# A fifth chunk kept on chip: int16 levels overlaid with bf16 operands, folding in three pieces, and a re-planned second-pass slot schedule

A Trainium2 kernel in raw Bass, reviewed for correctness before it was run.

## The reference

~~~python
import numpy as np
import jax
import jax.numpy as jnp
def _softmax(x, axis=-1):
    return jax.nn.softmax(x, axis=axis)
def _gelu(x):
    return jax.nn.gelu(x, approximate=True)
def _silu(x):
    return jax.nn.silu(x)
def _sigmoid(x):
    return jax.nn.sigmoid(x)
def _layernorm(x, axis=-1, eps=1e-5):
    m = jnp.mean(x, axis=axis, keepdims=True)
    v = jnp.var(x, axis=axis, keepdims=True)
    return (x - m) / jnp.sqrt(v + eps)
def _scatter_add(tgt, idx, src, axis=0):
    return tgt.at[idx].add(src)
def _segment_sum(src, seg, n):
    return jax.ops.segment_sum(src, seg, n)
kernel_name = 'mk_conv_preact_d1_conv_nchw64_bc1bca'
def setup_inputs(seed: int = 0):
    np.random.seed(seed)
    _w = jnp.asarray
    def _rec_inputs():
        import jax
        import jax.numpy as jnp
        _gk = jax.random.key(seed)
        x = -7.109e-05 + 0.9999 * jax.random.normal(jax.random.fold_in(_gk, 1), (16, 64, 256, 256), jnp.float32)
        return x
    x = _rec_inputs()
    def _L0_conv_setup():
        import jax, jax.numpy as jnp
        import numpy as np
        EPS = 1e-08
        QMAX = 127.0
        def _act_quant(x):
            xc = jnp.clip(x, -8.0, 8.0)
            s = jnp.maximum(jnp.max(jnp.abs(jax.lax.stop_gradient(xc))), EPS) / QMAX
            x_int = jnp.clip(jnp.round(xc / s), -QMAX, QMAX)
            return xc + jax.lax.stop_gradient(x_int * s - xc)
        def _weight_quant(w):
            s = jnp.maximum(jnp.mean(jnp.abs(w), axis=(1, 2, 3), keepdims=True), EPS)
            w_q = jnp.clip(jnp.round(w / s), -1.0, 1.0)
            return w + jax.lax.stop_gradient(w_q * s - w)
        key = jax.random.key(seed)
        k1, k2 = jax.random.split(key)
        x = jax.random.normal(k1, (16, 64, 256, 256), dtype=jnp.float32)
        w = jax.random.normal(k2, (64, 64, 1, 1), dtype=jnp.float32) * np.sqrt(2.0 / 64.0)
        return {'x': x, 'weight': w}
    _L0_conv_all = _L0_conv_setup()
    _L0_conv_in = {k: v for k, v in _L0_conv_all.items() if k in ('weight', )}
    del _L0_conv_all
    return {
        "x": x,
        "L0_conv_weight": _L0_conv_in["weight"],
    }
def reference(x, L0_conv_weight):
    import jax
    import jax.numpy as jnp
    def _L0_conv_ref(x, weight):
        import jax, jax.numpy as jnp
        import numpy as np
        EPS = 1e-08
        QMAX = 127.0
        def _act_quant(x):
            xc = jnp.clip(x, -8.0, 8.0)
            s = jnp.maximum(jnp.max(jnp.abs(jax.lax.stop_gradient(xc))), EPS) / QMAX
            x_int = jnp.clip(jnp.round(xc / s), -QMAX, QMAX)
            return xc + jax.lax.stop_gradient(x_int * s - xc)
        def _weight_quant(w):
            s = jnp.maximum(jnp.mean(jnp.abs(w), axis=(1, 2, 3), keepdims=True), EPS)
            w_q = jnp.clip(jnp.round(w / s), -1.0, 1.0)
            return w + jax.lax.stop_gradient(w_q * s - w)
        xq = _act_quant(x)
        wq = _weight_quant(weight)
        return jax.lax.conv_general_dilated(xq, wq, window_strides=(1, 1), padding=((0, 0), (0, 0)), lhs_dilation=(1, 1), rhs_dilation=(1, 1), dimension_numbers=('NCHW', 'OIHW', 'NCHW'), feature_group_count=1)
    def _gn(v, G=32, eps=1e-5):
        B_, C_, H_, W_ = v.shape
        g = v.reshape(B_, G, C_ // G, H_, W_)
        m = jnp.mean(g, axis=(2, 3, 4), keepdims=True)
        s = jnp.var(g, axis=(2, 3, 4), keepdims=True)
        return ((g - m) / jnp.sqrt(s + eps)).reshape(v.shape)
    def _ln_c(v, eps=1e-6):
        m = jnp.mean(v, axis=1, keepdims=True)
        s = jnp.var(v, axis=1, keepdims=True)
        return (v - m) / jnp.sqrt(s + eps)
    def _ln_t(v, eps=1e-5):
        m = jnp.mean(v, axis=-1, keepdims=True)
        s = jnp.var(v, axis=-1, keepdims=True)
        return (v - m) / jnp.sqrt(s + eps)
    def _to_tokens(v):
        B_, C_, H_, W_ = v.shape
        return v.reshape(B_, C_, H_ * W_).transpose(0, 2, 1)
    def _from_tokens(t, like):
        B_, C_, H_, W_ = like.shape
        return t.transpose(0, 2, 1).reshape(B_, C_, H_, W_)
    x = x + _L0_conv_ref(_gn(x), L0_conv_weight)
    return x
_drawn_inputs = setup_inputs
def setup_inputs(seed=0):
    import zlib
    import numpy as np
    out = dict(_drawn_inputs(seed))
    spreads = {}
    factors = {}
    for name, (base, spread) in spreads.items():
        noise = np.random.default_rng([zlib.crc32(name.encode()), seed]).standard_normal(out[name].shape)
        drawn = base * np.exp(spread * noise) if base else spread * noise
        out[name] = jnp.asarray(drawn.astype(out[name].dtype))
    for name, factor in factors.items():
        out[name] = (out[name] * factor).astype(out[name].dtype)
    return out
~~~

## The kernel before

This version passed the check below.

~~~python
from contextlib import ExitStack
import concourse.bass as bass
from concourse import mybir
ALU = mybir.AluOpType
ACT = mybir.ActivationFunctionType
AX_X = mybir.AxisListType.X
F32 = mybir.dt.float32
BF16 = mybir.dt.bfloat16
P = 128
COLS = 4096
HALF = COLS // 2
KEPT = 4
RING1 = 7
RING2 = 8
SLOTS = RING1 + KEPT
TURN = 2 * RING1
PRE = 8
BANK = 512
GROUPS_NORM = 32
GN_EPS = 1e-5
QUANT_EPS = 1e-8
QMAX = 127.0
CLIP = 8.0
ROUND = 1.5 * 2**23
FOLD = 3 * BANK
PLAIN = COLS - 2 * FOLD
def preact_quant_conv_kernel(nc: bass.Bass, x: bass.AP, weight: bass.AP, out: bass.AP):
    B, C, H, W = x.shape
    PIX = H * W
    CO = weight.shape[0]
    assert CO == C and 2 * C == P
    group_size = C // GROUPS_NORM * PIX
    TILES = B
    TC = C * PIX // (P * COLS)
    CHUNKS = TILES * TC
    N1 = CHUNKS - TC
    REST = TC - KEPT
    USES = REST + N1
    TURNS = (N1 - PRE) // TURN
    SHIFT = (-(USES - RING1)) % RING1
    EARLY = SLOTS + KEPT
    GC = P // (group_size // COLS)
    BLOCK1 = P // GC
    BLOCK2 = BLOCK1 // TC
    OWN = P // TC
    assert GC == 4 and BLOCK1 == 32 and BLOCK2 == 4 and OWN == GC * BLOCK2
    assert PRE + TURNS * TURN == N1 and TURNS * HALF == KEPT * COLS
    assert TC < EARLY <= 2 * TC and TC == RING2 and REST <= RING1
    flat = x.rearrange("b c h w -> (b c h w)")
    x_chunks = flat.rearrange("(k p f) -> k p f", p=P, f=COLS)
    x_rows = flat.rearrange("(t p c f) -> t c p f", p=P, c=TC, f=COLS)
    out_rows = out.rearrange("b c h w -> (b c h w)").rearrange("(t p c f) -> t c p f", p=P, c=TC, f=COLS)
    w_rows = weight.rearrange("o i a b -> o (i a b)")
    with ExitStack() as ctx:
        def sb(name, shape, dt=F32):
            return ctx.enter_context(nc.sbuf_tensor(name, shape, dt))
        def sem(name):
            return ctx.enter_context(nc.semaphore(name))
        ring = sb("ring", [P, SLOTS, COLS])
        halves = ring[:, :, :].rearrange("p s (h f) -> p (s h) f", h=2)
        levels = sb("levels", [P, 2, HALF])
        ints = sb("ints", [P, 2, HALF], BF16)
        folded = [levels[:, 0, 0:FOLD], ints[:, :, :].rearrange("p h f -> p (h f)").bitcast(F32)[:, 0:FOLD]]
        pair_junk = ints[:, 1, :]
        first_sums = sb("first_sums", [P, TC])
        first_sum = sb("first_sum", [P, 1])
        first_sq_sums = sb("first_sq_sums", [P, REST + TURNS])
        first_sq_maxs = sb("first_sq_maxs", [P, REST + TURNS])
        group_stats = sb("group_stats", [P, 2, N1 + 1])
        square_sums = sb("square_sums", [P, N1 + 1])
        square_maxs = sb("square_maxs", [P, N1 + 1])
        largest = sb("largest", [P, 1])
        peak = sb("peak", [1, 2])
        amax = sb("amax", [P, 8])
        row_stats = sb("row_stats", [P, 2, TILES])
        act_affine = sb("act_affine", [P, 2, TILES])
        tile_affine = sb("tile_affine", [P, 2, 2, 1])
        out_scale = sb("out_scale", [P, 1])
        w_small = sb("w_small", [P, 4])
        w_lhsT = sb("w_lhsT", [P, P], BF16)
        ident = sb("ident", [P, P])
        neg_mean1 = sb("neg_mean1", [P, P])
        neg_mean2 = sb("neg_mean2", [P, P])
        pick = sb("pick", [P, P])
        ones_row = sb("ones_row", [1, P])
        own_chunk = sb("own_chunk", [P, TC])
        bench, taken = levels[:, 1, :], [0]
        def small(cols):
            taken[0] += cols
            assert taken[0] <= HALF
            return bench[:, taken[0] - cols:taken[0]]
        w_dup = small(C)
        w_below = small(C)
        w_half = small(C // 2).bitcast(BF16)
        w_tern = small(P // 2).bitcast(BF16)
        ident_bf = small(P // 2).bitcast(BF16)
        in_block1 = small(P // BLOCK1)
        in_block2 = small(P // BLOCK2)
        heads1 = small(P // BLOCK1)
        parity = small(2)
        var_eps = small(N1 + 1)
        std = small(N1 + 1)
        work = small(2 * (N1 + 1)).rearrange("p (s n) -> p s n", s=2)
        by_row = small(2 * N1).rearrange("p (s t k) -> p s t k", s=2, k=TC)
        product = ctx.enter_context(nc.psum_tensor("product", [P, 2, HALF], F32))
        banks = product[:, :, :].rearrange("p h (b n) -> p (h b) n", n=BANK)
        parts_ps = [banks[:, b, :] for b in range(2)]
        first_mean_ps = banks[:, 2, 0:1]
        w_ps = banks[:, 3, 0:P]
        kept_squares = product[:, 1, :]
        var_ps = banks[:, 2, 0:N1 + 1]
        picked_ps = banks[:, 3, 0:2 * (N1 + 1)]
        row_ps = banks[0:1, 0, 0:P]
        peak_ps = banks[:, 1, 0:1]
        w_loaded = sem("w_loaded")
        filled = sem("filled")
        masked = sem("masked")
        masks_ready = sem("masks_ready")
        ident_ready = sem("ident_ready")
        matrices_ready = sem("matrices_ready")
        w_tern_ready = sem("w_tern_ready")
        w_transposed = sem("w_transposed")
        w_lhsT_ready = sem("w_lhsT_ready")
        kept_loaded = [sem(f"kept_loaded{c}") for c in range(KEPT)]
        first_summed = sem("first_summed")
        first_mean_made = sem("first_mean_made")
        first_mean_kept = sem("first_mean_kept")
        kept_squared = sem("kept_squared")
        first_merged = sem("first_merged")
        grouped = [sem(f"grouped{s}") for s in range(RING1)]
        x_folded = sem("x_folded")
        part_made = sem("part_made")
        mean_kept = sem("mean_kept")
        squared = sem("squared")
        maxed = sem("maxed")
        var_made = sem("var_made")
        var_kept = sem("var_kept")
        std_guess = sem("std_guess")
        rows_maxed = sem("rows_maxed")
        row_turned = sem("row_turned")
        picked = sem("picked")
        peak_kept = sem("peak_kept")
        peak_spread = sem("peak_spread")
        amax_guess = sem("amax_guess")
        quant_ready = sem("quant_ready")
        vec_step = sem("vec_step")
        loaded = [sem(f"loaded{s}") for s in range(SLOTS)]
        tile_affine_set = sem("tile_affine_set")
        scaled = sem("scaled")
        round_done = sem("round_done")
        clip_done = sem("clip_done")
        multiplied = sem("multiplied")
        combined = sem("combined")
        kept_stored = [sem(f"kept_stored{c}") for c in range(KEPT)]
        stored = [sem(f"stored{s}") for s in range(SLOTS)]
        def slot1(i):
            return (i + SHIFT) % RING1
        def loads1(i, t):
            first = [k for k in range(RING1) if slot1(k) == slot1(i)][0]
            return t * (16 * TURN // RING1) + 16 * ((i - first) // RING1 + 1)
        def slot2(t, c):
            if isinstance(t, int) and t * TC + c < EARLY:
                m = t * TC + c
                return RING1 + m if m < KEPT else m - KEPT
            return (c - EARLY + 2 * TC) % RING2
        def uses2(t, c):
            if isinstance(t, int) and t * TC + c < EARLY:
                return 1
            return t + ((c - EARLY) // RING2 + 2)
        block = ctx.enter_context(nc.Block())
        @block.sync
        def _(sp):
            for c in range(KEPT):
                sp.dma_start(ring[:, RING1 + c, :], x_rows[0, c]).then_inc(kept_loaded[c], 16)
            for i in range(REST):
                sp.dma_start(ring[:, slot1(i), :], x_rows[0, KEPT + i]).then_inc(grouped[slot1(i)], 16)
            def load1(g, t):
                i = REST + g
                if i >= RING1:
                    sp.wait_ge(maxed, t * TURN + (i - RING1 + 1))
                sp.dma_start(ring[:, slot1(i), :], x_chunks[t * TURN + (TC + g)]).then_inc(grouped[slot1(i)], 16)
            for g in range(PRE):
                load1(g, 0)
            with sp.Fori(0, TURNS) as t:
                for g in range(PRE, PRE + TURN):
                    load1(g, t)
            def load2(t, c):
                s = slot2(t, c)
                m = t * TC + c
                if isinstance(t, int) and m < SLOTS:
                    sp.wait_ge(maxed, USES - SLOTS + m + 1)
                elif isinstance(t, int) and m < EARLY:
                    sp.wait_ge(kept_stored[m - SLOTS], 16)
                else:
                    sp.wait_ge(stored[s], 16 * (uses2(t, c) - 1))
                sp.dma_start(ring[:, s, :], x_rows[t, c]).then_inc(loaded[s], 16)
            for c in range(KEPT, TC):
                load2(0, c)
            for c in range(TC):
                load2(1, c)
            with sp.Fori(2, TILES) as t:
                for c in range(TC):
                    load2(t, c)
            for c in range(KEPT):
                sp.wait_ge(kept_stored[c], 16)
            for s in range(SLOTS):
                last = max(m for m in range(KEPT, CHUNKS) if slot2(m // TC, m % TC) == s)
                sp.wait_ge(stored[s], 16 * uses2(last // TC, last % TC))
        @block.gpsimd
        def _(pool):
            pool.memset(own_chunk[:, :], 1.0).then_inc(filled, 1)
            pool.memset(in_block1, 1.0).then_inc(filled, 1)
            pool.memset(in_block2, 1.0).then_inc(filled, 1)
            pool.memset(heads1, 0.0).then_inc(filled, 1)
            pool.memset(ident[:, :], 0.0).then_inc(filled, 1)
            pool.memset(ident_bf, 0.0).then_inc(filled, 1)
            pool.wait_ge(filled, 6)
            for m, width, n in ((ident[:, :], 1, P), (ident_bf, 1, P), (heads1, BLOCK1, P // BLOCK1)):
                pool.affine_select(out=m, in_=m, compare_op=ALU.not_equal, fill=1.0, base=0,
                                   pattern=[[-width, n]], channel_multiplier=1).then_inc(ident_ready, 1)
            tables = [(own_chunk[:, :], OWN), (in_block1, BLOCK1), (in_block2, BLOCK2)]
            for table, width in tables:
                pool.affine_select(out=table, in_=table, compare_op=ALU.is_ge, fill=0.0, base=0,
                                   pattern=[[-width, P // width]], channel_multiplier=1).then_inc(masked, 1)
            pool.wait_ge(masked, 3)
            for table, width in tables:
                pool.affine_select(out=table, in_=table, compare_op=ALU.is_ge, fill=0.0, base=width - 1,
                                   pattern=[[width, P // width]], channel_multiplier=-1).then_inc(masks_ready, 1)
            def fold(g, t):
                i = REST + g
                chunk = ring[:, slot1(i), :]
                if isinstance(t, int) and t == 0 and g < 2:
                    pool.wait_ge(first_summed, 1)
                else:
                    pool.wait_ge(part_made, t * TURN + (g - 1))
                pool.wait_ge(grouped[slot1(i)], loads1(i, t))
                pool.tensor_tensor(folded[g % 2], chunk[:, PLAIN:PLAIN + FOLD], chunk[:, PLAIN + FOLD:COLS],
                                   ALU.add).then_inc(x_folded, 1)
            for g in range(PRE):
                fold(g, 0)
            with pool.Fori(0, TURNS) as t:
                for g in range(PRE, PRE + TURN):
                    fold(g, t)
        @block.scalar
        def _(act):
            for h in range(2):
                act.dma_start(w_dup[h:P:2, :], w_rows).then_inc(w_loaded, 16)
            def close(g, t):
                k = t * TURN + g
                act.wait_ge(part_made, k + 1)
                nc.scalar.activation(parts_ps[g % 2], parts_ps[g % 2], ACT.Copy,
                                     accum_out=group_stats[:, 0, bass.ds(k, 1)]).then_inc(mean_kept, 1)
            def squares(g, t):
                k = t * TURN + g
                chunk = ring[:, slot1(REST + g), :]
                act.wait_ge(mean_kept, k + 1)
                nc.scalar.activation(chunk, chunk, ACT.Square, bias=group_stats[:, 0, bass.ds(k, 1)],
                                     accum_out=square_sums[:, bass.ds(k, 1)]).then_inc(squared, 1)
            def squares_of_rest(i):
                chunk = ring[:, slot1(i), :]
                act.wait_ge(first_mean_kept, 1)
                nc.scalar.activation(chunk, chunk, ACT.Square, bias=group_stats[:, 0, N1:N1 + 1],
                                     accum_out=first_sq_sums[:, i:i + 1]).then_inc(squared, 1)
            def squares_of_kept(t):
                nc.scalar.activation(kept_squares, halves[:, bass.ds(t + 2 * RING1, 1), :], ACT.Square,
                                     bias=group_stats[:, 0, N1:N1 + 1],
                                     accum_out=first_sq_sums[:, bass.ds(t + REST, 1)]).then_inc(kept_squared, 1)
            def turn(t, last=False):
                for g in range(PRE, PRE + TURN):
                    if not (last and g + 1 == PRE + TURN):
                        close(g + 1, t)
                    squares(g, t)
                    if g == PRE + 1:
                        squares_of_kept(t)
            for i in range(REST):
                squares_of_rest(i)
            close(0, 0)
            for g in range(PRE):
                close(g + 1, 0)
                squares(g, 0)
            with act.Fori(0, TURNS - 1) as t:
                turn(t)
            turn(TURNS - 1, last=True)
            act.wait_ge(var_kept, 1)
            nc.scalar.activation(std, var_eps, ACT.Sqrt).then_inc(std_guess, 1)
            act.wait_ge(peak_spread, 1)
            nc.scalar.activation(amax[:, 0:1], peak_ps, ACT.Sqrt).then_inc(amax_guess, 1)
            act.wait_ge(quant_ready, 1)
            def store(t, c):
                s = slot2(t, c)
                done = kept_stored[c] if isinstance(t, int) and t == 0 and c < KEPT else stored[s]
                act.wait_ge(combined, t * (2 * TC) + 2 * (c + 1))
                act.dma_start(out_rows[t, c], ring[:, s, :]).then_inc(done, 16)
            def row_tile(t):
                for c in range(TC):
                    a = c // (TC // 2)
                    if c % (TC // 2) == 0:
                        nc.scalar.activation(tile_affine[:, a, :, :], act_affine[:, :, bass.ds(t, 1)],
                                             ACT.Copy).then_inc(tile_affine_set, 1)
                        act.wait_ge(tile_affine_set, t * 2 + (a + 1))
                    s = slot2(t, c)
                    if isinstance(t, int) and t == 0 and c < KEPT:
                        act.wait_ge(kept_loaded[c], 16)
                    else:
                        act.wait_ge(loaded[s], 16 * uses2(t, c))
                    for h in range(2):
                        if not (isinstance(t, int) and t == 0 and c == 0):
                            act.wait_ge(round_done, t * (2 * TC) + (2 * c + h - 1))
                        nc.scalar.activation(levels[:, h, :], halves[:, 2 * s + h, :], ACT.Identity,
                                             bias=tile_affine[:, a, 1, :],
                                             scale=tile_affine[:, a, 0, :]).then_inc(scaled, 1)
                    if c > 0:
                        store(t, c - 1)
                    elif not (isinstance(t, int) and t == 0):
                        store(t - 1, TC - 1)
            row_tile(0)
            row_tile(1)
            with act.Fori(2, TILES) as t:
                row_tile(t)
            store(TILES - 1, TC - 1)
        @block.vector
        def _(dve):
            steps = [0]
            def then(instruction):
                steps[0] += 1
                instruction.then_inc(vec_step, 1)
                dve.wait_ge(vec_step, steps[0])
            nc.vector.memset(ones_row[:, :], 1.0).then_inc(matrices_ready, 1)
            dve.wait_ge(ident_ready, 3)
            nc.vector.tensor_scalar(pick[:, :].rearrange("p (k j e) -> p k j e", k=TC, j=GC),
                                    heads1.rearrange("p (k j e) -> p k j e", k=1, e=1)
                                    .broadcast_to([P, TC, GC, BLOCK2]),
                                    1.0, None, ALU.mult).then_inc(matrices_ready, 1)
            then(nc.vector.tensor_reduce(parity, ident[:, :].rearrange("p (i h) -> p h i", h=2), AX_X, ALU.add))
            dve.wait_ge(masks_ready, 3)
            for m, table, width in ((neg_mean1, in_block1, BLOCK1), (neg_mean2, in_block2, BLOCK2)):
                nc.vector.tensor_scalar(m[:, :].rearrange("p (q e) -> p q e", e=width),
                                        table.rearrange("p (q e) -> p q e", e=1).broadcast_to([P, P // width, width]),
                                        -1.0 / group_size, None, ALU.mult).then_inc(matrices_ready, 1)
            dve.wait_ge(w_loaded, 32)
            then(nc.vector.tensor_reduce(w_small[:, 0:1], w_dup, AX_X, ALU.add, apply_absolute_value=True))
            then(nc.vector.tensor_scalar(w_small[:, 1:2], w_small[:, 0:1], 1.0 / C, QUANT_EPS, ALU.mult, ALU.max))
            then(nc.vector.tensor_scalar(w_small[:, 2:3], w_small[:, 1:2], 0.5, None, ALU.mult))
            then(nc.vector.tensor_scalar(w_small[:, 3:4], w_small[:, 1:2], -0.5, None, ALU.mult))
            then(nc.vector.tensor_scalar(w_below, w_dup, w_small[:, 3:4], None, ALU.is_lt))
            then(nc.vector.scalar_tensor_tensor(w_half, w_dup, w_small[:, 2:3], w_below, ALU.is_gt, ALU.subtract))
            nc.vector.tensor_tensor(w_tern.rearrange("p (i h) -> p i h", h=2),
                                    w_half.rearrange("p (i h) -> p i h", h=1).broadcast_to([P, C, 2]),
                                    parity.rearrange("p (i h) -> p i h", i=1).broadcast_to([P, C, 2]),
                                    ALU.mult).then_inc(w_tern_ready, 1)
            dve.wait_ge(w_transposed, 1)
            nc.vector.tensor_copy(w_lhsT[:, :], w_ps).then_inc(w_lhsT_ready, 1)
            for c in range(TC):
                if c < KEPT:
                    s = RING1 + c
                    dve.wait_ge(kept_loaded[c], 16)
                else:
                    s = slot1(c - KEPT)
                    dve.wait_ge(grouped[s], loads1(c - KEPT, 0))
                then(nc.vector.scalar_tensor_tensor(pair_junk, halves[:, 2 * s, :], 0.0, halves[:, 2 * s + 1, :],
                                                    ALU.add, ALU.add, accum_out=first_sums[:, c:c + 1]))
            nc.vector.tensor_reduce(first_sum[:, :], first_sums[:, :], AX_X, ALU.add).then_inc(first_summed, 1)
            dve.wait_ge(first_mean_made, 1)
            nc.vector.tensor_copy(group_stats[:, 0, N1:N1 + 1], first_mean_ps).then_inc(first_mean_kept, 1)
            def maxima(g, t):
                k = t * TURN + g
                dve.wait_ge(squared, k + (REST + 1))
                nc.vector.tensor_reduce(square_maxs[:, bass.ds(k, 1)], ring[:, slot1(REST + g), :], AX_X,
                                        ALU.max).then_inc(maxed, 1)
            def maxima_of_rest(i):
                dve.wait_ge(squared, i + 1)
                nc.vector.tensor_reduce(first_sq_maxs[:, i:i + 1], ring[:, slot1(i), :], AX_X,
                                        ALU.max).then_inc(maxed, 1)
            def maxima_of_kept(t):
                dve.wait_ge(kept_squared, t + 1)
                return nc.vector.tensor_reduce(first_sq_maxs[:, bass.ds(t + REST, 1)], kept_squares, AX_X, ALU.max)
            def merge_first():
                nc.vector.tensor_reduce(square_sums[:, N1:N1 + 1], first_sq_sums[:, :], AX_X,
                                        ALU.add).then_inc(first_merged, 1)
                then(nc.vector.tensor_reduce(square_maxs[:, N1:N1 + 1], first_sq_maxs[:, :], AX_X, ALU.max))
            def turn(t, last=False):
                for g in range(PRE, PRE + TURN):
                    if last and g + 1 == PRE + TURN:
                        dve.wait_ge(var_made, 1)
                        nc.vector.tensor_scalar(var_eps, var_ps, -1.0, GN_EPS,
                                                ALU.mult, ALU.add).then_inc(var_kept, 1)
                    maxima(g, t)
                    if g == PRE + 1:
                        if last:
                            then(maxima_of_kept(t))
                            merge_first()
                        else:
                            maxima_of_kept(t)
            for i in range(REST):
                maxima_of_rest(i)
            for g in range(PRE):
                maxima(g, 0)
            with dve.Fori(0, TURNS - 1) as t:
                turn(t)
            turn(TURNS - 1, last=True)
            half_rstd = group_stats[:, 1, :]
            dve.wait_ge(std_guess, 1)
            then(nc.vector.reciprocal(work[:, 0, :], std))
            then(nc.vector.tensor_tensor(work[:, 1, :], work[:, 0, :], var_eps, ALU.mult))
            then(nc.vector.tensor_tensor(work[:, 0, :], work[:, 1, :], std, ALU.add))
            then(nc.vector.reciprocal(half_rstd, work[:, 0, :]))
            dve.wait_ge(maxed, USES)
            then(nc.vector.tensor_tensor(work[:, 0, :], square_maxs[:, :], half_rstd, ALU.mult))
            then(nc.vector.tensor_tensor(work[:, 1, :], work[:, 0, :], half_rstd, ALU.mult))
            nc.vector.tensor_reduce(largest[:, :], work[:, 1, :], AX_X, ALU.max).then_inc(rows_maxed, 1)
            dve.wait_ge(row_turned, 1)
            then(nc.vector.tensor_reduce(peak[:, 0:1], row_ps, AX_X, ALU.max))
            then(nc.vector.tensor_scalar(peak[:, 0:1], peak[:, 0:1], 4.0, CLIP * CLIP, ALU.mult, ALU.min))
            nc.vector.tensor_scalar(peak[:, 1:2], peak[:, 0:1], QUANT_EPS * QUANT_EPS, None,
                                    ALU.max).then_inc(peak_kept, 1)
            own = own_chunk[:, :].rearrange("p (t k) -> p t k", t=1).broadcast_to([P, TILES - 1, TC])
            dve.wait_ge(picked, 1)
            for i in range(2):
                at = picked_ps[:, i * (N1 + 1):i * (N1 + 1) + N1].rearrange("p (t k) -> p t k", k=TC)
                then(nc.vector.tensor_tensor(by_row[:, i, :, :], at, own, ALU.mult))
            then(nc.vector.tensor_reduce(row_stats[:, :, 1:TILES], by_row, AX_X, ALU.add))
            then(nc.vector.tensor_copy(row_stats[:, :, 0:1], group_stats[:, :, N1:N1 + 1]))
            dve.wait_ge(amax_guess, 1)
            then(nc.vector.reciprocal(amax[:, 1:2], amax[:, 0:1]))
            then(nc.vector.tensor_tensor(amax[:, 2:3], amax[:, 1:2], peak_ps, ALU.mult))
            then(nc.vector.tensor_tensor(amax[:, 3:4], amax[:, 2:3], amax[:, 0:1], ALU.add))
            then(nc.vector.reciprocal(amax[:, 4:5], amax[:, 3:4]))
            then(nc.vector.tensor_scalar(amax[:, 5:6], amax[:, 4:5], 4.0 * QMAX, None, ALU.mult))
            then(nc.vector.tensor_scalar(act_affine[:, 0, :], row_stats[:, 1, :], amax[:, 5:6], None, ALU.mult))
            then(nc.vector.tensor_tensor(act_affine[:, 1, :], act_affine[:, 0, :], row_stats[:, 0, :], ALU.mult))
            nc.vector.tensor_scalar(out_scale[:, :], amax[:, 3:4], 0.5 / QMAX, w_small[:, 1:2],
                                    ALU.mult, ALU.mult).then_inc(quant_ready, 1)
            dve.wait_ge(quant_ready, 1)
            def quantise(h, u):
                dve.wait_ge(scaled, u + 1)
                nc.vector.tensor_scalar(ints[:, h, :], levels[:, h, :], ROUND, -ROUND,
                                        ALU.add, ALU.add).then_inc(round_done, 1)
                dve.wait_ge(round_done, u + 1)
                nc.vector.tensor_scalar(ints[:, h, :], ints[:, h, :], QMAX, -QMAX,
                                        ALU.min, ALU.max).then_inc(clip_done, 1)
            def combine(s, h, u):
                dve.wait_ge(multiplied, u + 1)
                part = halves[:, 2 * s + h, :]
                nc.vector.scalar_tensor_tensor(part, product[:, h, :], out_scale[:, :], part,
                                               ALU.mult, ALU.add).then_inc(combined, 1)
            quantise(0, 0)
            def row_tile(t, last=False):
                for c in range(TC):
                    for h in range(2):
                        u = t * (2 * TC) + (2 * c + h)
                        if not (last and c + 1 == TC and h == 1):
                            quantise(1 - h, u + 1)
                        combine(slot2(t, c), h, u)
            row_tile(0)
            row_tile(1)
            with dve.Fori(2, TILES - 1) as t:
                row_tile(t)
            row_tile(TILES - 1, last=True)
        @block.tensor
        def _(pe):
            pe.wait_ge(matrices_ready, 4)
            pe.wait_ge(w_tern_ready, 1)
            pe.matmul(w_ps, w_tern, ident_bf, start=True, stop=True).then_inc(w_transposed, 1)
            def part(g, t):
                i = REST + g
                if not (isinstance(t, int) and t == 0 and g < 2):
                    pe.wait_ge(mean_kept, t * TURN + (g - 1))
                pe.wait_ge(grouped[slot1(i)], loads1(i, t))
                for n in range(PLAIN // BANK):
                    pe.matmul(parts_ps[g % 2], neg_mean1[:, :], ring[:, slot1(i), n * BANK:(n + 1) * BANK],
                              start=(n == 0), stop=False)
                pe.wait_ge(x_folded, t * TURN + (g + 1))
                for n in range(FOLD // BANK):
                    mm = pe.matmul(parts_ps[g % 2], neg_mean1[:, :], folded[g % 2][:, n * BANK:(n + 1) * BANK],
                                   start=False, stop=(n + 1 == FOLD // BANK))
                mm.then_inc(part_made, 1)
            pe.wait_ge(first_summed, 1)
            pe.matmul(first_mean_ps, neg_mean2[:, :], first_sum[:, :], start=True, stop=True).then_inc(first_mean_made, 1)
            for g in range(PRE):
                part(g, 0)
            with pe.Fori(0, TURNS) as t:
                for g in range(PRE, PRE + TURN):
                    part(g, t)
            pe.wait_ge(first_merged, 1)
            pe.matmul(var_ps[:, N1:N1 + 1], neg_mean2[:, :], square_sums[:, N1:N1 + 1], start=True, stop=True)
            pe.wait_ge(squared, USES)
            pe.matmul(var_ps[:, 0:N1], neg_mean1[:, :], square_sums[:, 0:N1], start=True, stop=True).then_inc(var_made, 1)
            pe.wait_ge(rows_maxed, 1)
            pe.matmul(row_ps, largest[:, :], ident[:, :], start=True, stop=True).then_inc(row_turned, 1)
            pe.matmul(picked_ps, pick[:, :], group_stats[:, :, :].rearrange("p s n -> p (s n)"),
                      start=True, stop=True).then_inc(picked, 1)
            pe.wait_ge(peak_kept, 1)
            pe.matmul(peak_ps, ones_row[:, :], peak[:, 1:2], start=True, stop=True).then_inc(peak_spread, 1)
            pe.wait_ge(w_lhsT_ready, 1)
            pe.wait_ge(quant_ready, 1)
            def row_tile(t):
                for c in range(TC):
                    for h in range(2):
                        u = t * (2 * TC) + (2 * c + h)
                        pe.wait_ge(clip_done, u + 1)
                        if not (isinstance(t, int) and t == 0 and c == 0):
                            pe.wait_ge(combined, u - 1)
                        for n in range(HALF // BANK):
                            mm = pe.matmul(product[:, h, n * BANK:(n + 1) * BANK], w_lhsT[:, :],
                                           ints[:, h, n * BANK:(n + 1) * BANK], start=True, stop=True)
                        mm.then_inc(multiplied, 1)
            row_tile(0)
            with pe.Fori(1, TILES) as t:
                row_tile(t)
_INS = ['x', 'L0_conv_weight']
_OUTS = [((16, 64, 256, 256), 'float32')]
def kernel(**inputs):
    import numpy as _np
    import concourse.bacc as _bacc
    from concourse import mybir as _mybir
    from concourse.bass_utils import run_bass_kernel_spmd as _run
    nc = _bacc.Bacc("TRN2", target_bir_lowering=False, num_devices=1)
    arrays, args = {}, []
    for name in _INS:
        a = _np.ascontiguousarray(inputs[name])
        arrays[f"in_{name}_dram"] = a
        args.append(nc.dram_tensor(f"in_{name}_dram", a.shape, _mybir.dt.from_np(a.dtype), kind="ExternalInput").ap())
    for i, (shape, dtype) in enumerate(_OUTS):
        dt = _mybir.dt.from_np(_np.dtype(dtype))
        args.append(nc.dram_tensor(f"out_{i}_dram", shape, dt, kind="ExternalOutput").ap())
    preact_quant_conv_kernel(nc, *args)
    r = _run(nc, [arrays], core_ids=[0])
    return r.results[0]["out_0_dram"]
~~~

## The change

The change frees 16 KiB per partition so that five chunks of the first tile, rather than four, stay in SBUF between the statistics pass and the quantised convolution. To do this it writes the quantisation levels as int16, so that the conversion on ScalarE's write does the rounding. The bf16 matmul operands, the folding scratch and the small tables then share those same bytes. GpSimd's fold is cut into three 512-column pieces with a handshake per piece, and the kept chunks' squares are taken in eight parts of 2560 columns. The early-slot plan of the second pass is capped at two tiles, so that the runtime loop starts from a regular eight-slot ring.

~~~diff
--- before.py
+++ after.py
@@ -5,12 +5,13 @@
 ACT = mybir.ActivationFunctionType
 AX_X = mybir.AxisListType.X
 F32 = mybir.dt.float32
 BF16 = mybir.dt.bfloat16
+I16 = mybir.dt.int16
 P = 128
 COLS = 4096
 HALF = COLS // 2
-KEPT = 4
+KEPT = 5
 RING1 = 7
 RING2 = 8
 SLOTS = RING1 + KEPT
 TURN = 2 * RING1
@@ -20,10 +21,10 @@
 GN_EPS = 1e-5
 QUANT_EPS = 1e-8
 QMAX = 127.0
 CLIP = 8.0
-ROUND = 1.5 * 2**23
-FOLD = 3 * BANK
+PIECES = 3
+FOLD = PIECES * BANK
 PLAIN = COLS - 2 * FOLD
 def preact_quant_conv_kernel(nc: bass.Bass, x: bass.AP, weight: bass.AP, out: bass.AP):
     B, C, H, W = x.shape
     PIX = H * W
@@ -37,15 +38,16 @@
     REST = TC - KEPT
     USES = REST + N1
     TURNS = (N1 - PRE) // TURN
     SHIFT = (-(USES - RING1)) % RING1
-    EARLY = SLOTS + KEPT
+    KEPT_PART = KEPT * COLS // TURNS
+    EARLY = min(SLOTS + KEPT, 2 * TC)
     GC = P // (group_size // COLS)
     BLOCK1 = P // GC
     BLOCK2 = BLOCK1 // TC
     OWN = P // TC
     assert GC == 4 and BLOCK1 == 32 and BLOCK2 == 4 and OWN == GC * BLOCK2
-    assert PRE + TURNS * TURN == N1 and TURNS * HALF == KEPT * COLS
+    assert PRE + TURNS * TURN == N1 and TURNS * KEPT_PART == KEPT * COLS and KEPT_PART % BANK == 0
     assert TC < EARLY <= 2 * TC and TC == RING2 and REST <= RING1
     flat = x.rearrange("b c h w -> (b c h w)")
     x_chunks = flat.rearrange("(k p f) -> k p f", p=P, f=COLS)
     x_rows = flat.rearrange("(t p c f) -> t c p f", p=P, c=TC, f=COLS)
@@ -57,12 +59,13 @@
         def sem(name):
             return ctx.enter_context(nc.semaphore(name))
         ring = sb("ring", [P, SLOTS, COLS])
         halves = ring[:, :, :].rearrange("p s (h f) -> p (s h) f", h=2)
-        levels = sb("levels", [P, 2, HALF])
-        ints = sb("ints", [P, 2, HALF], BF16)
-        folded = [levels[:, 0, 0:FOLD], ints[:, :, :].rearrange("p h f -> p (h f)").bitcast(F32)[:, 0:FOLD]]
-        pair_junk = ints[:, 1, :]
+        kept_parts = ring[:, RING1:SLOTS, :].rearrange("p s f -> p (s f)").rearrange("p (t e) -> p t e", e=KEPT_PART)
+        levels = sb("levels", [P, 2, HALF], I16)
+        ints = levels[:, :, :].bitcast(BF16)
+        shared = levels[:, :, :].rearrange("p h f -> p (h f)").bitcast(F32)
+        folded = [shared[:, n * BANK:(n + 1) * BANK] for n in range(PIECES)]
         first_sums = sb("first_sums", [P, TC])
         first_sum = sb("first_sum", [P, 1])
         first_sq_sums = sb("first_sq_sums", [P, REST + TURNS])
         first_sq_maxs = sb("first_sq_maxs", [P, REST + TURNS])
@@ -83,13 +86,13 @@
         neg_mean2 = sb("neg_mean2", [P, P])
         pick = sb("pick", [P, P])
         ones_row = sb("ones_row", [1, P])
         own_chunk = sb("own_chunk", [P, TC])
-        bench, taken = levels[:, 1, :], [0]
+        taken = [0]
         def small(cols):
             taken[0] += cols
             assert taken[0] <= HALF
-            return bench[:, taken[0] - cols:taken[0]]
+            return shared[:, taken[0] - cols:taken[0]]
         w_dup = small(C)
         w_below = small(C)
         w_half = small(C // 2).bitcast(BF16)
         w_tern = small(P // 2).bitcast(BF16)
@@ -106,9 +109,10 @@
         banks = product[:, :, :].rearrange("p h (b n) -> p (h b) n", n=BANK)
         parts_ps = [banks[:, b, :] for b in range(2)]
         first_mean_ps = banks[:, 2, 0:1]
         w_ps = banks[:, 3, 0:P]
-        kept_squares = product[:, 1, :]
+        pair_junk = product[:, 1, :]
+        kept_squares = product[:, :, :].rearrange("p h f -> p (h f)")[:, 2 * HALF - KEPT_PART:2 * HALF]
         var_ps = banks[:, 2, 0:N1 + 1]
         picked_ps = banks[:, 3, 0:2 * (N1 + 1)]
         row_ps = banks[0:1, 0, 0:P]
         peak_ps = banks[:, 1, 0:1]
@@ -128,8 +132,9 @@
         kept_squared = sem("kept_squared")
         first_merged = sem("first_merged")
         grouped = [sem(f"grouped{s}") for s in range(RING1)]
         x_folded = sem("x_folded")
+        piece_summed = sem("piece_summed")
         part_made = sem("part_made")
         mean_kept = sem("mean_kept")
         squared = sem("squared")
         maxed = sem("maxed")
@@ -146,9 +151,8 @@
         vec_step = sem("vec_step")
         loaded = [sem(f"loaded{s}") for s in range(SLOTS)]
         tile_affine_set = sem("tile_affine_set")
         scaled = sem("scaled")
-        round_done = sem("round_done")
         clip_done = sem("clip_done")
         multiplied = sem("multiplied")
         combined = sem("combined")
         kept_stored = [sem(f"kept_stored{c}") for c in range(KEPT)]
@@ -202,9 +206,9 @@
                 for c in range(TC):
                     load2(t, c)
             for c in range(KEPT):
                 sp.wait_ge(kept_stored[c], 16)
-            for s in range(SLOTS):
+            for s in range(RING1 + EARLY - SLOTS):
                 last = max(m for m in range(KEPT, CHUNKS) if slot2(m // TC, m % TC) == s)
                 sp.wait_ge(stored[s], 16 * uses2(last // TC, last % TC))
         @block.gpsimd
         def _(pool):
@@ -228,15 +232,19 @@
                                    pattern=[[width, P // width]], channel_multiplier=-1).then_inc(masks_ready, 1)
             def fold(g, t):
                 i = REST + g
                 chunk = ring[:, slot1(i), :]
-                if isinstance(t, int) and t == 0 and g < 2:
-                    pool.wait_ge(first_summed, 1)
-                else:
-                    pool.wait_ge(part_made, t * TURN + (g - 1))
                 pool.wait_ge(grouped[slot1(i)], loads1(i, t))
-                pool.tensor_tensor(folded[g % 2], chunk[:, PLAIN:PLAIN + FOLD], chunk[:, PLAIN + FOLD:COLS],
-                                   ALU.add).then_inc(x_folded, 1)
+                for n in range(PIECES):
+                    if isinstance(t, int) and t == 0 and g == 0:
+                        pool.wait_ge(first_summed, 1)
+                    elif n + 1 < PIECES:
+                        pool.wait_ge(piece_summed, t * (TURN * (PIECES - 1)) + ((g - 1) * (PIECES - 1) + n + 1))
+                    else:
+                        pool.wait_ge(part_made, t * TURN + g)
+                    a = PLAIN + n * BANK
+                    pool.tensor_tensor(folded[n], chunk[:, a:a + BANK], chunk[:, a + FOLD:a + FOLD + BANK],
+                                       ALU.add).then_inc(x_folded, 1)
             for g in range(PRE):
                 fold(g, 0)
             with pool.Fori(0, TURNS) as t:
                 for g in range(PRE, PRE + TURN):
@@ -261,9 +269,9 @@
                 act.wait_ge(first_mean_kept, 1)
                 nc.scalar.activation(chunk, chunk, ACT.Square, bias=group_stats[:, 0, N1:N1 + 1],
                                      accum_out=first_sq_sums[:, i:i + 1]).then_inc(squared, 1)
             def squares_of_kept(t):
-                nc.scalar.activation(kept_squares, halves[:, bass.ds(t + 2 * RING1, 1), :], ACT.Square,
+                nc.scalar.activation(kept_squares, kept_parts[:, bass.ds(t, 1), :], ACT.Square,
                                      bias=group_stats[:, 0, N1:N1 + 1],
                                      accum_out=first_sq_sums[:, bass.ds(t + REST, 1)]).then_inc(kept_squared, 1)
             def turn(t, last=False):
                 for g in range(PRE, PRE + TURN):
@@ -304,9 +312,9 @@
                     else:
                         act.wait_ge(loaded[s], 16 * uses2(t, c))
                     for h in range(2):
                         if not (isinstance(t, int) and t == 0 and c == 0):
-                            act.wait_ge(round_done, t * (2 * TC) + (2 * c + h - 1))
+                            act.wait_ge(multiplied, t * (2 * TC) + (2 * c + h - 1))
                         nc.scalar.activation(levels[:, h, :], halves[:, 2 * s + h, :], ACT.Identity,
                                              bias=tile_affine[:, a, 1, :],
                                              scale=tile_affine[:, a, 0, :]).then_inc(scaled, 1)
                     if c > 0:
@@ -432,12 +440,9 @@
                                     ALU.mult, ALU.mult).then_inc(quant_ready, 1)
             dve.wait_ge(quant_ready, 1)
             def quantise(h, u):
                 dve.wait_ge(scaled, u + 1)
-                nc.vector.tensor_scalar(ints[:, h, :], levels[:, h, :], ROUND, -ROUND,
-                                        ALU.add, ALU.add).then_inc(round_done, 1)
-                dve.wait_ge(round_done, u + 1)
-                nc.vector.tensor_scalar(ints[:, h, :], ints[:, h, :], QMAX, -QMAX,
+                nc.vector.tensor_scalar(ints[:, h, :], levels[:, h, :], QMAX, -QMAX,
                                         ALU.min, ALU.max).then_inc(clip_done, 1)
             def combine(s, h, u):
                 dve.wait_ge(multiplied, u + 1)
                 part = halves[:, 2 * s + h, :]
@@ -468,13 +473,12 @@
                 pe.wait_ge(grouped[slot1(i)], loads1(i, t))
                 for n in range(PLAIN // BANK):
                     pe.matmul(parts_ps[g % 2], neg_mean1[:, :], ring[:, slot1(i), n * BANK:(n + 1) * BANK],
                               start=(n == 0), stop=False)
-                pe.wait_ge(x_folded, t * TURN + (g + 1))
-                for n in range(FOLD // BANK):
-                    mm = pe.matmul(parts_ps[g % 2], neg_mean1[:, :], folded[g % 2][:, n * BANK:(n + 1) * BANK],
-                                   start=False, stop=(n + 1 == FOLD // BANK))
-                mm.then_inc(part_made, 1)
+                for n in range(PIECES):
+                    pe.wait_ge(x_folded, t * (TURN * PIECES) + (g * PIECES + n + 1))
+                    pe.matmul(parts_ps[g % 2], neg_mean1[:, :], folded[n], start=False,
+                              stop=(n + 1 == PIECES)).then_inc(piece_summed if n + 1 < PIECES else part_made, 1)
             pe.wait_ge(first_summed, 1)
             pe.matmul(first_mean_ps, neg_mean2[:, :], first_sum[:, :], start=True, stop=True).then_inc(first_mean_made, 1)
             for g in range(PRE):
                 part(g, 0)
~~~

## The check

The check is the build for the chip, then a run in the instruction-level simulator with its race detector on. The run must end, and the outputs must be finite and agree with the reference within bounds. The ways it can end:

A. it passes
B. a data race: two accesses to the same memory (SBUF, PSUM or DRAM) that nothing orders, a PSUM bank conflict among them
C. a semaphore race: a wait that different increments can meet, or an increment or clear that is not ordered with a wait and can change what the wait sees
D. deadlock or hang: instructions wait on each other for ever, whether the build finds the cycle, the simulator stops, or the run times out
E. NaN or inf turns up in an output or on the way
F. wrong values: finite, but they differ from the reference by more than the check allows
G. a read of memory that was never written or still holds another tile's data, or an access out of bounds
H. the build refuses the kernel: no space, an operand or instruction that the hardware rules do not allow, or a check of the builder such as low-precision accumulation
I. the chip stops the program with an error

## The review, before the run

Constants: TC=8, N1=120, KEPT=5, REST=3, USES=123, SLOTS=12, TURNS=8, SHIFT=3, KEPT_PART=2560, EARLY=min(17,16)=16. Every assertion holds.

**Space.** `ring` grows to 192 KiB and `levels` is 8 KiB. Before, the three big buffers took 176+16+8 KiB. The total is still 200 KiB plus the small tables, so it fits.

**Overlay in `shared`.** The tables fill columns 0–1053, over `folded` at 0–1535.
- The weight tables and masks are consumed before `first_summed`, because DVE has waited on `w_transposed` by then. The first fold waits for `first_summed`.
- `var_eps` is written after `var_made`, which follows every PE part. `std`, `work` and `by_row` come later still.
- ScalarE's first `levels` write waits for `quant_ready`. Safe.

**Folding.** `piece_summed` gains 2 per chunk and 28 per turn. `x_folded` gains 3 per chunk and 42 per turn. `part_made` gains 1 per chunk. Each wait names the previous use of the same piece. Safe.

**PSUM.** `pair_junk` is fp32 in banks 4–7. `kept_squares` covers columns 1536–4095, banks 3–7. `w_ps` in bank 3 is read before the sums, and `picked_ps` is written after `rows_maxed`. PE meanwhile uses banks 0–2. Rewriting `kept_squares` is ordered through load, `maxed` and `part_made`: the wait reaches 14t+7, and the previous reader is covered at 14t. Safe.

**Levels.** ScalarE reuses `levels[:, h, :]` after `multiplied >= u-1`, so PE has finished operand u-2. The clip in place is 16-bit to 16-bit at the same addresses. The remaining numeric doubt is whether the int16 write rounds to nearest or truncates.

**Phase-two slots, loads.** Chunks m=5..15 take slots 0..10. For m<12 the wait is `maxed >= 112+m`, which matches the last phase-one user of the slot. For m=12..15 the wait is `kept_stored[m-12]`. From tile 2 on, slot c takes chunk c, with use number t. The loads are right.

**Phase-two slots, stores.** This place deserves the least trust. The last chunk of a tile is stored by the next tile's trip: `store(t - 1, TC - 1)`. For tile 1 that happens inside `with act.Fori(2, TILES) as t`, where `t - 1` is a runtime expression.

`slot2` then fails `isinstance(t, int)` and returns (7-16+16)%8 = 7. But chunk (1,7) is m=15, and 15 < EARLY=16. SP loaded it into slot 10, ScalarE waited on `loaded[10]`, and DVE's unrolled `row_tile(1)` combined it in slot 10.

With the old EARLY=15, m=15 was not early. Both forms then gave (7-15+16)%8 = 0, so the loop agreed with the unrolled tile. The assertion `EARLY <= 2 * TC` admits 16, but this store needs `EARLY < 2 * TC`.

Consequences on the loop's first trip:
- ScalarE issues `out_rows[1,7]` from slot 7 after `combined >= 32`. Slot 7 held chunk (1,4). SP refills it with (2,7) after `stored[7] >= 16`, which the store of (1,4) meets. ScalarE waits for `loaded[7] >= 32` only later, at c=7. Nothing orders the stray store's read against that load's write.
- The stray store also adds 16 to `stored[7]`. That increment is not ordered with SP's wait for 16, and it can meet the wait for 32 that guards load (3,7). That is a semaphore race, but it comes with completion, after the data access.
- `stored[10]` never rises, yet SP ends with `sp.wait_ge(stored[10], 16)`, since the final loop covers slots 0..10. Without the detector the run would hang there, and output chunk (1,7) would be wrong.

The memory conflict on slot 7 comes earliest in the run. If the detector reported only at the end, the hang would show first.

Chances: A 3%, B 53%, C 17%, D 20%, E 1%, F 3%, G 1%, H 2%, I 0%.

Forecast: B.

## The result

The version failed with a semaphore race.

~~~text
SemaphoreRace: SP (I-2400) waits for semaphore $172 stored7 >= 16, which can be met by Activation (I-999) (incremented it to 16) and also by Activation (I-1051) (incremented it to 32): on hardware the wait may pass after either.
~~~

## The repair

A later version passed the same check. Against the failing version:

~~~diff
--- before.py
+++ after.py
@@ -40,7 +40,7 @@
     TURNS = (N1 - PRE) // TURN
     SHIFT = (-(USES - RING1)) % RING1
     KEPT_PART = KEPT * COLS // TURNS
-    EARLY = min(SLOTS + KEPT, 2 * TC)
+    EARLY = min(SLOTS + KEPT, 2 * TC - 1)
     GC = P // (group_size // COLS)
     BLOCK1 = P // GC
     BLOCK2 = BLOCK1 // TC
~~~

## Why

**The fault.** KEPT=5 makes SLOTS=12, so `EARLY = min(SLOTS + KEPT, 2 * TC)` is min(17, 16) = 16. Chunk (1,7) is m = 15, which is below 16, so for an integer tile number it counts as early. The early branch of `slot2` gives it slot 15 - 5 = 10. SP loads it there, and ScalarE and VectorE process it there in the unrolled `row_tile(1)`.

Its store is issued by the next tile's trip, at `store(t - 1, TC - 1)` inside `with act.Fori(2, TILES) as t`. There `t - 1` is not a Python int, so `isinstance(t, int)` fails and `slot2` returns (7 - 16 + 16) % 8 = 7. The store of (1,7) therefore reads slot 7 and adds 16 to `stored[7]`.

**How the message comes about.** The increments of `stored[7]` can be counted.
- The kept chunk (0,0) uses slot 7 but signals `kept_stored[0]`.
- Chunks (0,5) to (0,7) use slots 0 to 2.
- In tile 1, slot 7 belongs to m = 12, chunk (1,4). Its store is the first increment, to 16.
- The next is the misdirected store on the loop's first trip, t = 2, which brings the value to 32.

On SP's side, no static load waits on `stored`, since every m in tiles 0 and 1 is below EARLY. The closing wait on slot 7 asks for 240. The wait for 16 is therefore the one for load (2,7): `uses2` is t + (-9 // 8 + 2) = t, so at t = 2 it asks for 16 * (2 - 1).

ScalarE issues the misdirected store after `combined` reaches 32 and needs nothing from load (2,7) to do so. The increment to 32 is thus not ordered after SP's wait for 16. Either increment can meet that wait, as the tool says.

**Other consequences in the code, not run.**
- Load (2,7) writes slot 7 with nothing ordering it against the misdirected store's read.
- Output chunk (1,7) would get slot 7's contents.
- `stored[10]` is never incremented, while SP's closing loop over `range(RING1 + EARLY - SLOTS)`, slots 0 to 10, waits for it to reach 16.

**The repair.** `min(SLOTS + KEPT, 2 * TC - 1)` gives 15. Chunk (1,7) is then not early, and the integer and runtime forms both give (7 - 15 + 16) % 8 = 0. SP loads it into slot 0 after `stored[0] >= 16`, and the loop's first trip stores it from slot 0.

Slot 7 in the loop now belongs to c = 6. The wait for 16 before load (2,6) is met by the store of (1,4). The next increment is the store of (2,6), which depends on that load. The closing loop covers slots 0 to 9, each of which is stored. This removes the misdirected store itself, so it is a cure and not a silencing.

The int16 levels, the shared bytes, the three fold pieces and the 2560-column squares have nothing to do with the failure. They are unchanged in the version that passed. The pass also answers the review's doubt about int16 rounding, as far as this check goes.

**Not settled.** The output does not show whether the detector would also have reported the conflict on slot 7, or why the semaphore race was reported first.

## On a chip

Yes, by the code, though no chip run is shown: output chunk (1,7) would be stored from the wrong slot, and SP's closing wait on `stored[10]` could never be met, so the kernel would hang. The Trainium skill's page "DMA: Bandwidth & Descriptors" adds that two DMAs in flight on one semaphore can fill a wait early, so load (2,7) could overwrite slot 7 while the store of (1,4) still reads it.

## The review in hindsight

The review found the cause and chose another letter. The deciding step was comparing the two forms of `slot2` for one chunk: slot 10 through the integer branch, slot 7 through the runtime expression `t - 1`. Its remark that "this store needs `EARLY < 2 * TC`" is the bound that the repair sets. It also named the unordered increment on `stored[7]` against SP's wait for 16, which is the reported race.

What went wrong was the ranking: "That is a semaphore race, but it comes with completion, after the data access." It assumed that the detector reports in the order in which one DMA reads and then increments. A data conflict also needs the second access, load (2,7), and that load stands behind the very wait that two increments can meet. By the code the store of (1,4) alone can meet that wait, so the load is unordered against the misdirected store; the output does not show whether the detector judges this before it settles the wait.

The code alone does not fix which report comes first. It did show that the semaphore fault sits on the guard of the conflicting load, which is reason to rate C well above 17%.

## What to carry to other kernels

When a slot plan has a special case for compile-time indices and a formula for runtime ones, evaluate both for every item that crosses the boundary, above all for work that one trip defers to the next. An item that both forms address, here the last of the unrolled part, must get the same slot and the same semaphore from both; the assertion `EARLY <= 2 * TC` did not show that it does. A completion that lands on the wrong slot's semaphore can be reported as a semaphore race, even where a data conflict and a missing increment follow from the same line.
